# A change to a kernel

A Trainium2 kernel in raw Bass for eight cores. Each change is traced through the code before it is run; then its result is given, and at the end why.

## The inputs

From the reference program:

~~~python
kernel_name = 'mk_metaformer_d2_conv_nchw128_8f74b1'
~~~

The reference program's inputs, by name, type and shape, before any split over the cores:

~~~text
x: float32 [16, 128, 28, 28]
L0_conv_W: float32 [128, 128, 3, 3]
L0_ffn_sigma: float32 [16]
L0_ffn_phi: float32 [4096, 16]
L0_ffn_M_u: float32 [4, 3, 128, 128]
L0_ffn_M_phi_plus: float32 [4, 16, 128, 128]
L0_ffn_M_phi_minus: float32 [4, 16, 128, 128]
L0_ffn_log_weights: float32 [4]
L0_ffn_gumbel: float32 [4]
L1_conv_weights: float32 [128, 128, 3, 3]
L1_conv_bias: float32 [128]
L1_ffn_gate_w: float32 [64, 128]
L1_ffn_gate_b: float32 [64]
L1_ffn_weight1: float32 [64, 129, 512]
L1_ffn_weight2: float32 [64, 513, 128]
~~~

## The kernel

This version passes the check below. Parts that the changes do not touch are left out, as marked.

~~~python
from contextlib import ExitStack
import concourse.bass as bass
from concourse import mybir
F32 = mybir.dt.float32
BF16 = mybir.dt.bfloat16
ALU = mybir.AluOpType
ACT = mybir.ActivationFunctionType
AX_X = mybir.AxisListType.X
CORES = 8
IMAGES = 16
B, C, H, W = IMAGES // CORES, 128, 28, 28
T = H * W
# ... lines 13 to 22 left out
GROUPS = 4
# ... lines 24 to 37 left out
QUAD = 4
CHUNK_QUADS = (13, 12, 12, 12, 13, 12, 12, 12)
CHUNKS = len(CHUNK_QUADS)
ROW_GROUPS = (0, 1, 2, 3), (4, 5), (6,), (7,)
FMAX = QUAD * max(CHUNK_QUADS)
YB = 4
UC = 2 * 3 * B * 2 * QUAD
YR = 2 * B * 2 * QUAD
E, HID, O = 64, 512, 128
HC = HID // 128
TT, NT = 112, T // 112
EG = E // GROUPS
TE = 4
TSTEPS = EG // TE
W2_EARLY = 3
W2_LOADS = 2
W1_STEP = 2
W1_LOADS = EG // W1_STEP
W1_PARTS = (EG * (TSTEPS - 1) // TSTEPS, EG // TSTEPS)
def chunk_start(n):
    return QUAD * sum(CHUNK_QUADS[:n])
# ... lines 59 to 108 left out
    on = {(t.j, t.tap, g) for tiles in DISTANCE_STEPS[:PIECE_STEPS] for g, t in enumerate(tiles) if t.on_act}
# ... lines 110 to 208 left out
        over = m.sb("over", [128, PER_GROUP, TAPS, GROUPS])
# ... lines 210 to 238 left out
        combined, cut = m.sems("combined cut")
# ... lines 240 to 524 left out
def spectral_forward(nc, dram, const, gates, sp_, mat, mat_in, tab, tab_out, x, fp, parts_stored):
    PAD = N_LAG - 1
    wts, hard, sig = gates["wts"], gates["hard"], gates["sig"]
    with ExitStack() as ctx:
# ... lines 529 to 550 left out
        def bank(k, p, ri):
            src = fwd[k][2 * p + ri][:, 0:NF].rearrange("c (q f) -> c q f", f=QUAD)
            return src[:, :, :, None].to_broadcast([128, NF // QUAD, QUAD, 2 if p == 0 else 1])
# ... lines 554 to 678 left out
def banks_of(n):
    nq = CHUNK_QUADS[n]
    return [(y, min(GROUPS, nq - GROUPS * y)) for y in range(-(-nq // GROUPS))]
def store_rows(eng, dram, yc, n, y, quads, y_out):
    for f in range(QUAD):
        if quads == 1:
            own = yc[RG * f + f:RG * (f + 1):QUAD, y, 0:C]
        else:
            own = yc[f:RG * quads:QUAD, y, f * C:(f + 1) * C]
        eng.dma_start(dram["yt"][n, y, f, 0:YR // QUAD * quads], own).then_inc(y_out, 16)
def load_rows(eng, dram, ys, n, y_in):
# ... lines 690 to 692 left out
    for r in range(2):
        first = r * QUAD * nq
        eng.dma_start(ys[first:first + GROUPS * QUAD * full, n], rows[r, 0:GROUPS * QUAD * full]).then_inc(y_in, 16)
        if nq % GROUPS:
            first += GROUPS * QUAD * full
            eng.dma_start(ys[first:first + QUAD, n], rows[r, GROUPS * QUAD * full::GROUPS]).then_inc(y_in, 16)
def spectral_apply(nc, dram, sp_, mat, mat_in, tab, tab_out, gf1, ys, yc_last, idft, rows_in, late_out, idft_in):
# ... lines 700 to 703 left out
    with ExitStack() as ctx:
        m = Mem(nc, ctx, "bm")
        gf = [m.sb("gf0", [128, 2 * FMAX, C])[:], gf1]
        uc = m.sb("uc", [128, 2, FMAX // QUAD, UC])
# ... lines 708 to 716 left out
        def pieces(n):
            out = []
            for y, quads in banks_of(n):
# ... lines 720 to 733 left out
        def gather_rows(eng, group):
            for n in ROW_GROUPS[group]:
                for y, _ in banks_of(n):
                    eng.wait_ge(y_out[y], 16 * QUAD * (uses(n, y) + 1))
                load_rows(eng, dram, ys, n, rows_in[group])
        @block.sync
        def _(sp):
# ... lines 741 to 744 left out
            for n in range(CHUNKS - 1):
# ... lines 746 to 748 left out
                for y, quads in banks_of(n):
                    sp.wait_ge(y_dve if y % 2 else y_act, copies(n, y))
                    store_rows(sp, dram, yc, n, y, quads, y_out[y] if n < CHUNKS - 2 else late_out)
# ... lines 752 to 764 left out
        def _(pe):
            def make(s, q):
                n, odd = divmod(s, 2)
                nf, f0 = QUAD * CHUNK_QUADS[n], chunk_start(n)
# ... lines 769 to 778 left out
            def apply(s, y, quads, ri, columns):
                n, odd = divmod(s, 2)
                nf = QUAD * CHUNK_QUADS[n]
                table = uc[:, n % 2].rearrange("c q (t s) -> c q t s", t=2)
                matrices = by_column(odd, nf)
                first, last = columns.start == 0, quads == 1 or columns.stop == 512
# ... lines 785 to 794 left out
                for g in range(GROUPS):
                    quad = GROUPS * y + (0 if quads == 1 else g)
                    f = ri * nf + QUAD * quad
                    own = slice(f + g, f + g + 1) if quads == 1 else slice(f, f + QUAD)
                    wide = own.stop - own.start
                    mm = pe.matmul(yp[RG * g:RG * (g + 1), y, columns], table[:, quad, ri, YR // 2 * odd:YR // 2 * odd + YR],
                                   matrices[:, columns.start // wide:columns.stop // wide, own],
                                   start=(odd == 0 and ri == 0), stop=(odd == 1 and ri == 1 and last))
                if ri == 1 and last:
                    if (y, quads) == banks_of(n)[-1]:
# ... lines 805 to 809 left out
            for s in range(SETS):
                for q in range(NQ):
                    if s + 1 < SETS:
                        make(s + 1, q)
                    for *piece, steps in pieces(s // 2):
                        if steps == q + 1:
                            apply(s, *piece)
        def take(eng, copy, mine, g_taken, y_taken):
            def matrices(s, q):
                n, odd = divmod(s, 2)
                nf = QUAD * CHUNK_QUADS[n]
                if q == mine:
                    if s == 1:
                        eng.wait_ge(tab_out, 16 * (CHUNKS - 2))
                        eng.wait_ge(uc_copied, 2)
                    if s >= 2:
                        eng.wait_ge(applied, s - 1)
                eng.wait_ge(g_made, s * NQ + q + 1)
                out = by_column(odd, nf)[:, q * EQ:(q + 1) * EQ]
                copy(out, gp[:, q % GB, 0:EQ * 2 * nf].rearrange("p (e f) -> p e f", e=EQ)).then_inc(g_taken, 1)
            def results(n, y, quads):
                last = n == CHUNKS - 1
                if last:
                    eng.wait_ge(g_made, (SETS - 1) * NQ)
                elif uses(n, y):
                    eng.wait_ge(y_out[y], 16 * QUAD * uses(n, y))
                banks = banks_of(n)
                if (y, quads) == banks[-1]:
                    eng.wait_ge(applied, 2 * n + 2)
                else:
                    eng.wait_ge(y_made, sum(len(banks_of(i)) - 1 for i in range(n)) + y + 1)
                wide = 1 if quads == 1 else QUAD
                to, of = (t[:, y, 0:wide * C] for t in (yc_last if last else yc, yp))
                copy(to.rearrange("p (f e) -> p f e", f=wide), of.rearrange("p (e f) -> p f e", f=wide)).then_inc(y_taken, 1)
            for q in range(mine, NQ, 2):
                matrices(0, q)
            for s in range(SETS):
                n, odd = divmod(s, 2)
                mine_left = [(y, quads) for y, quads in banks_of(n) if odd and y % 2 == mine]
                for q in range(mine, NQ, 2):
                    if s + 1 < SETS:
                        matrices(s + 1, q)
                    if mine_left and q >= max(p[4] for p in pieces(n) if p[0] == mine_left[0][0]):
                        results(n, *mine_left.pop(0))
                for y, quads in mine_left:
                    results(n, y, quads)
        @block.scalar
        def _(act):
            take(act, lambda o, i: act.activation(o, i, ACT.Copy), 0, g_act, y_act)
        @block.vector
        def _(dve):
            take(dve, dve.tensor_copy, 1, g_dve, y_dve)
def load_experts(eng, dram, w1, w1_in, loads, first=0):
    for i in loads:
        to, of = ((i - n) * W1_STEP for n in (first, 0))
        eng.dma_start(w1[:, to:to + W1_STEP], dram["w1"][:, of:of + W1_STEP]).then_inc(w1_in[i], 16)
def inverse_and_conv(nc, dram, const, mask, x, ys, yc_last, idft, part, rows_in, late_out, idft_in, room, gate, gate_in,
                     w1a, w1b, w1_in, w2a, w2_in):
    with ExitStack() as ctx:
        m = Mem(nc, ctx, "cc")
        xpad = m.sb("xpad", [128, B, HP, WP])
        w = m.sb("w", [128, TAPS, C])
        bias = m.sb("bias", [128, 1])
        inv = m.banks("inv", 2 * B)
        norm = Norm(nc, ctx, "cn", const, 0, m.banks("stat", QUARTERS), quarter(x), frame_inner(xpad), room)
        acc = inv
        inv_ok, masked, last_out, restored, conv_ok, w_in, framed = m.sems("inv_ok masked last_out restored conv_ok w_in framed")
        last = CHUNKS - 1
        block = ctx.enter_context(nc.Block())
        def loads(n):
            return 2 * (1 + (CHUNK_QUADS[n] % GROUPS > 0))
        @block.sync
        def _(sp):
            sp.wait_ge(late_out, 16 * QUAD * len(banks_of(last - 1)))
            load_rows(sp, dram, ys, last - 1, rows_in[2])
            for y, quads in banks_of(last):
                store_rows(sp, dram, yc_last, last, y, quads, last_out)
            sp.wait_ge(last_out, 16 * QUAD * len(banks_of(last)))
            load_rows(sp, dram, ys, last, rows_in[3])
            sp.dma_start(w[:], dram["w_conv"]).then_inc(w_in, 16)
# ... lines 890 to 896 stand in the diff
            for i in range(W2_LOADS):
                sp.dma_start(w2a[:, i], dram["w2"][:, i]).then_inc(w2_in[i], 16)
        @block.gpsimd
        def _(pool):
            pool.memset(xpad[:, :, 0:HP:HP - 1, :], 0.0).then_inc(framed, 1)
            pool.memset(xpad[:, :, 1:H + 1, 0:WP:WP - 1], 0.0).then_inc(framed, 1)
        @block.tensor
        def _(pe):
            def back(k, p, n):
                used = 2 * QUAD * CHUNK_QUADS[n]
                return pe.matmul(inv[2 * k + p][:, 0:HALF], ys[0:used, n, B * p + k], idft[0:used, n, p],
                                 start=(n == 0), stop=(n == last))
            for group, chunks in enumerate(ROW_GROUPS):
                pe.wait_ge(rows_in[group], 16 * sum(loads(n) for n in chunks))
                for n in chunks:
                    pe.wait_ge(idft_in[n // (CHUNKS // 2)], 16)
                    for k in range(B):
                        for p in range(2):
                            mm = back(k, p, n)
                            if n == last:
                                mm.then_inc(inv_ok, 1)
            norm.pe_means(pe, [(restored, 2 * b + 2) for b in range(B)])
            norm.pe_variances(pe)
            norm.pe_spreads(pe)
            pe.wait_ge(w_in, 32)
            pe.wait_ge(framed, 2)
            for q in range(QUARTERS):
                b, h = divmod(q, 2)
                pe.wait_ge(norm.normed, 2 * b + 2)
                for tap in range(TAPS):
                    dy, dx = divmod(tap, 3)
                    r0 = h * ROWS + dy
                    mm = pe.matmul(acc[q][:, 0:HALF], w[:, tap], xpad[:, b, r0:r0 + ROWS, dx:dx + W],
                                   start=(tap == 0), stop=(tap == TAPS - 1))
# ... lines 931 to 936 stand in the diff
        def _(dve):
            for k in range(B):
                for p in range(2):
                    dve.wait_ge(inv_ok, 2 * k + p + 1)
                    dve.tensor_tensor(part[:, 2 * k + p], inv[2 * k + p][:, 0:HALF], mask[:, p:T:2], ALU.mult).then_inc(masked, 1)
                for p in range(2):
                    dve.wait_ge(masked, 2 * k + p + 1)
                    dve.tensor_tensor(x[:, k, p:T:2], x[:, k, p:T:2], part[:, 2 * k + p], ALU.add).then_inc(restored, 1)
            norm.dve_centre(dve)
            norm.dve_invert(dve)
            norm.dve_scale(dve)
            dve.wait_ge(w_in, 32)
            for q in range(QUARTERS):
                dve.wait_ge(conv_ok, q + 1)
                dve.scalar_tensor_tensor(quarter(x)(q), acc[q][:, 0:HALF], bias[:, 0:1], quarter(x)(q), ALU.add, ALU.add)
def layer1_route(nc, dram, const, x, probs, px, room, gate, gate_in, w2b, w2_in):
    with ExitStack() as ctx:
        m = Mem(nc, ctx, "cr")
        z = m.sb("z", [128, B, T])
        zt = m.sb("zt", [TT, B, NT, C])
        col = m.sb("col", [128, 4])
        top = m.sb("top", [128, 8])
        carry = m.sb("carry", [128, 2])
        turned = m.psum("turned", 4)
        lgp = m.banks("lgp", 2)
        sum_p = m.banks("sum", 1)[0]
        gw, gb = gate
        norm = Norm(nc, ctx, "ctn", const, 1, [turned[:, q] for q in range(QUARTERS)], quarter(x), lambda q: grid(quarter(z)(q)), room)
        lg, rest = (norm.sq.rearrange("p q t -> p (q t)")[:, i * T:(i + 1) * T] for i in range(2))
        pt = z[0:TT].rearrange("p b t -> p (b t)")[:, 0:NT * B * E].rearrange("p (i e) -> p i e", i=NT)
        logits_ok, biased, neg_ok, exp_ok, step, kept = m.sems("logits_ok biased neg_ok exp_ok step kept")
        turn_ok, turn_taken, summed, px_zero = m.sems("turn_ok turn_taken summed px_zero")
        pr = probs
        block = ctx.enter_context(nc.Block())
        @block.sync
        def _(sp):
            for i in range(2):
                if i == 1:
                    sp.wait_ge(norm.spread, QUARTERS)
                sp.dma_start(w2b[i], dram["w2"][:, W2_LOADS, :, i]).then_inc(w2_in[W2_LOADS + i], 16)
        @block.gpsimd
        def _(pool):
            pool.wait_ge(kept, 1)
            pool.memset(px[:], 0.0).then_inc(px_zero, 1)
        @block.tensor
        def _(pe):
            norm.pe_means(pe)
            norm.pe_variances(pe)
            norm.pe_spreads(pe)
            pe.wait_ge(gate_in, 32)
            pe.wait_ge(norm.normed, QUARTERS)
            for h in range(2):
                for k in range(B):
                    mm = pe.matmul(lgp[h][E * k:E * (k + 1), 0:HALF], gw, z[:, k, cols(h)], start=True, stop=True)
                mm.then_inc(logits_ok, 1)
            def turn(banks, source):
                for i in range(NT):
                    mm = pe.transpose(turned[0:TT, banks + i // 4, (i % 4) * C:(i % 4 + 1) * C], source[:, i * TT:(i + 1) * TT],
                                      const["ident"][:])
                mm.then_inc(turn_ok, 1)
            for k in range(B):
                turn(2 * k, z[:, k])
            hold_clock(pe, const, sum_p, HOLD_MAX)
            pe.wait_ge(kept, 1)
            pe.wait_ge(turn_taken, 1)
            turn(0, pr[:])
            hold_clock(pe, const, sum_p, HOLD_TURN)
            pe.wait_ge(turn_taken, 3)
            for k in range(B):
                for i in range(NT):
                    mm = pe.matmul(sum_p[:, E * k:E * (k + 1)], zt[:, k, i], pt[:, i, E * k:E * (k + 1)],
                                   start=(i == 0), stop=(i == NT - 1))
            mm.then_inc(summed, 1)
        @block.scalar
        def _(act):
            norm.act_squares(act)
            norm.act_roots(act)
            act.wait_ge(gate_in, 32)
            for h in range(2):
                act.wait_ge(logits_ok, h + 1)
# ... lines 1017 to 1054 left out
def layer1_experts(nc, dram, const, px, w1a, w1b, w1_in, w2a, w2b, w2_in, probs, x):
# ... lines 1056 to 1059 left out
    with ExitStack() as ctx:
# ... lines 1061 to 1077 left out
        later = w1a[:].rearrange("p e g h -> p (e g h)").rearrange("p (i g c n) -> p i g c n", g=GROUPS, c=HALF_C, n=TE * O)
        def w2(load, i):
# ... lines 1080 to 1084 left out
            return later[:, place, :, i], w1_in[place + (load == LOADS - 1 and i == 1)], 32
# ... lines 1086 to 1090 left out
        def _(sp):
            sp.dma_start(b1[:], dram["b1"]).then_inc(b1_in, 16)
            sp.dma_start(b2[:], dram["b2"]).then_inc(b2_in, 16)
            for load in range(W2_EARLY, LOADS):
                if load < LOADS - 1:
                    sp.wait_ge(w1_used, load - W2_EARLY + 1)
                    sp.dma_start(later[:, load - W2_EARLY], dram["w2"][:, load]).then_inc(w1_in[load - W2_EARLY], 16)
                else:
                    for i in range(HALF_C):
                        sp.wait_ge(w1_used, load - W2_EARLY + 1 + i)
                        sp.dma_start(later[:, load - W2_EARLY, :, i], dram["w2"][:, load, :, i]).then_inc(w1_in[load - W2_EARLY + i], 16)
# ... lines 1102 to 1112 left out
        def _(pe):
# ... lines 1114 to 1130 left out
            for e in range(EG):
                if e % W1_STEP == 0:
                    pe.wait_ge(w1_in[e // W1_STEP], 16)
                if e == TURN_AT:
                    turn(0)
                w1, at = (w1a, e) if e < W1_PARTS[0] else (w1b, e - W1_PARTS[0])
# ... lines 1137 to 1139 left out
                if e % W1_STEP == W1_STEP - 1:
# ... lines 1141 to 1172 left out
        def _(dve):
            dve.wait_ge(b1_in, 16)
            for half in range(2):
                dve.wait_ge(w1_used, (half + 1) * EG // 2 // W1_STEP)
# ... lines 1177 to 1188 left out
def build(nc, dram):
    with ExitStack() as ctx:
# ... lines 1191 to 1195 left out
        parts_stored, late_out = m.sems("parts_stored late_out")
# ... lines 1197 to 1199 left out
        w1_in = [m.sem(f"w1_in{i}") for i in range(W1_LOADS)]
# ... lines 1201 to 1209 left out
        sizes = (CHUNKS * 2 * B * C, B * T, len(banks_of(CHUNKS - 1)) * 512)
# ... lines 1211 to 1215 left out
        with ExitStack() as hats_ctx:
# ... lines 1217 to 1219 left out
            tab = gf1.rearrange("p f e -> p (f e)")[:, 0:NF // QUAD * UC].rearrange("p (q c) -> p q c", c=UC)
# ... lines 1221 to 1223 left out
            spectral_apply(nc, dram, sp_, mat, mat_in, tab, tab_out, gf1, ys, yc_last, idft, rows_in, late_out, idft_in)
        w1a = m.sb("w1a", [128, W1_PARTS[0], GROUPS, HID], side="right")
        w1b = odd.rearrange("p (e g h) -> p e g h", e=W1_PARTS[1], g=GROUPS)
# ... lines 1227 to 1231 left out
        inverse_and_conv(nc, dram, const, mask, x, ys, yc_last, idft, part, rows_in, late_out, idft_in, room, gate, gate_in,
                         w1a, w1b, w1_in, w2a, w2_in)
# ... lines 1234 to 1237 left out
        layer1_experts(nc, dram, const, px, w1a, w1b, w1_in, w2a, w2b, w2_in, probs, x)
def _transform_tables(np):
# ... lines 1240 to 1246 left out
    for n, nq in enumerate(CHUNK_QUADS):
        for i in range(nq):
            y, g = divmod(i, GROUPS)
            groups = min(GROUPS, max(CHUNK_QUADS) - GROUPS * y)
            for r, part in enumerate((re, im)):
                for k in range(QUAD):
                    row = r * QUAD * nq + GROUPS * QUAD * y + groups * k + g
                    inv[row, n] = part[:, chunk_start(n) + QUAD * i + k].reshape(HALF, 2).T * (2.0 / T)
# ... lines 1255 to 1285 left out
SCRATCH = {"utab": (CHUNKS, C, FMAX // QUAD, UC), "yt": (CHUNKS, YB, QUAD, YR // QUAD * GROUPS, C)}
PARTS = {"mat_parts": (SLOTS, K_F, 3, 2, MP), "hat_parts": (128, 3, NF)}
def kernel(**inputs):
# ... lines 1289 to 1293 left out
    dram = {k: nc.dram_tensor(f"in_{k}", a.shape, F32, kind="ExternalInput").ap() for k, a in shared.items()}
    dram["x"] = nc.dram_tensor("in_x", images[0].shape, F32, kind="ExternalInput").ap()
    dram |= {k: nc.dram_tensor(f"scratch_{k}", shape, F32).ap() for k, shape in SCRATCH.items()}
    dram |= {k: nc.dram_tensor(f"scratch_{k}", shape, BF16).ap() for k, shape in PARTS.items()}
    dram["out"] = nc.dram_tensor("out", (C, B, T), F32, kind="ExternalOutput").ap()
# ... lines 1299 to 1303 left out
~~~

## The check

Each version is built for the chip and then run in the instruction-level simulator with its race detector on. The run must end, and the outputs must be finite and agree with the reference within bounds. A version can fail by a data race, a semaphore race, a deadlock, NaN or inf, wrong values, a read of memory that it has not written, or a refusal by the build. The simulator fills memory that was never written with NaN and refuses most reads of bytes that still belong to an earlier tile. The race detector takes semaphore waits and drains, with what follows from them, as order. Queue order serves between TensorE's matmuls and transposes, except in the row-tile case below; on another engine it does not order a compute instruction's write after an earlier compute instruction's read, whatever the distance. It also counts as data races, when nothing orders them, two engines on one PSUM bank and 32-partition quadrant, reads included; two matmuls from different row tiles of one tiling mode into one bank and quadrant; and two Pool instructions in which different Q7 cores both read or both write the same 16 partitions, the cores being counted from each operand's start partition. A wait on an engine's compute instruction covers its earlier compute instructions. Most reads of SBUF or PSUM bytes last written under another tensor's name are refused, padding included.

## Change 1, to the kernel above

~~~diff
--- before.py
+++ after.py
@@ -890,7 +890,6 @@
             sp.dma_start(bias[:], dram["b_conv"]).then_inc(w_in, 16)
             for dst, name in zip(gate, ("gate_w", "gate_b")):
                 sp.dma_start(dst, dram[name]).then_inc(gate_in, 16)
-            load_experts(sp, dram, w1a, w1_in, range(W1_PARTS[0] // W1_STEP))
             sp.wait_ge(inv_ok, 2 * B)
             load_experts(sp, dram, w1b, w1_in, range(W1_PARTS[0] // W1_STEP, W1_LOADS), W1_PARTS[0] // W1_STEP)
             sp.wait_ge(restored, 2 * B)
@@ -931,6 +930,8 @@
                 mm.then_inc(conv_ok, 1)
         @block.scalar
         def _(act):
+            act.wait_ge(late_out, 16 * QUAD * len(banks_of(last - 1)))
+            load_experts(act, dram, w1a, w1_in, range(W1_PARTS[0] // W1_STEP))
             norm.act_squares(act)
             norm.act_roots(act)
         @block.vector
~~~

### Trace

1. The diff has two hunks.
 - Hunk 1, sync queue of `inverse_and_conv`: removes `load_experts(sp, dram, w1a, w1_in, range(W1_PARTS[0] // W1_STEP))`, which touches `w1a` and `w1_in[0..5]`.
 - Hunk 2, scalar queue of the same block: adds `act.wait_ge(late_out, ...)` and the same loads issued by `act`, ahead of `norm.act_squares` and `norm.act_roots`.

2. Constants. EG = 64 // 4 = 16 and TSTEPS = 16 // 4 = 4, so W1_PARTS = (12, 4) and W1_LOADS = 8. The moved range is 0..5. Trip 0 writes `w1a[:, 0:2]` from `dram["w1"][:, 0:2]` into `w1_in[0]`; trip 3 covers 6:8; trip 5 covers 10:12, the end of `w1a`. With `first=0`, `to` equals `of`. The indices are unchanged and in bounds, and tensor sizes do not change.

3. Removal from sync. Before the old line, that queue had waited on `late_out` and on `last_out`, and had issued the row loads and the `w`, `bias` and gate loads. After it comes `sp.wait_ge(inv_ok, 2 * B)`, then the `w1b` loads 6 and 7. Does anything left on sync lose a wait? The removed line held no wait, so the `w1b` loads still follow both `last_out` and `inv_ok` = 4.

4. Legality. The DMA skill page names SP and ACT as the HWDGE issuers; a plain fp32 DRAM-to-SBUF copy with no cast is allowed from ACT. Each load has 128 partitions of 2·4·512·4 = 16 KiB, far below the descriptor limit.

5. Can the new wait be met? `late_out` receives the stores where `n < CHUNKS - 2` is false. The loop is `range(CHUNKS - 1)`, so only n = 6 counts. CHUNK_QUADS[6] = 12 gives 3 banks, 4 stores each, 16 apiece: 192. The wait is 16·4·3 = 192. Those stores were issued by sync in the previous block and depend on nothing in this one. Two engines waiting on the same final value is no conflict, and no printed line adds to `late_out` afterwards. No hang here.

6. What old bytes may lie under `w1a`? It is allocated after `hats_ctx` and after `spectral_apply` closes, so freed tensors such as `gf0`, `uc` and `yc` may be beneath. Is ACT ordered after the compute that used them? In this block Pool memsets `xpad` with no wait, and sync stores `yc_last` after only `late_out`, which says nothing of the last copies. Passing code of this form indicates that the end of a block orders the engines. ACT takes part as sync does. The allocation and block-end code themselves are left out.

7. DMAs in flight across that boundary are the sharper question. `yc` is read by the chunk stores. Chunk 6 is closed by the new `late_out` wait at its full count. Chunks 0 to 5 use `y_out[y]`; `gather_rows` waits `16 * QUAD * (uses(n, y) + 1)` for row groups (0..3) and (4, 5). Groups 0 and 1 are not gathered in the inverse block, so their gather belongs to the earlier one, though its call lines are left out. The DMA skill page says the full increment means that all data landed, and every one of these waits is on a full count.

8. Table stores from `tab`, which sits in `gf1`, use `tab_out`; `take` waits 16·6 = 96 at s = 1 on both copy engines, inside the earlier block. That source is quiet.

9. Does the lost `last_out` order matter to `w1a`? Its stores read `yc_last`, which is passed into this very block and is still live when `w1a` is allocated, as are `ys`, `idft` and `part`. A separate live tensor does not share bytes with `w1a`. The regions carved near `odd` concern `w1b`, whose place on sync stays.

10. Semaphores. `w1_in[0]` now takes 16 from ACT's queue and later 16 from sync for `later[:, 0]`. That second load waits `w1_used` ≥ 1, which follows PE's `wait_ge(w1_in[0], 16)`; the last, split load waits one step more for its second half. So no increment from sync can help meet the wait of 16, and per-load semaphores keep separate copies apart.

11. Neighbours on ACT: `act_squares` and `act_roots` come after the issues and touch norm buffers, not `w1a`. The first readers of `w1a` are PE matmuls, each pair of experts behind `w1_in[e // 2]` ≥ 16.

12. Forecast: the riskiest access is ACT's early write into `w1a` over bytes of the old `yc`; `act.wait_ge(late_out, 16 * QUAD * len(banks_of(last - 1)))` closes it. The remaining doubt is the left-out allocation lines. A pass is expected.

Verdict before the run: it passes the check (chance of passing: 84 in 100).

### Result

The version passed the check. It also gave the right result on a Trainium2 chip.

## Why change 1 passed

A near version failed with a data race:

~~~text
RaceCondition: Single-core race (core 0)
WRITE(k_w1a) without proper synchronization with prior op READ(bm_yc) that updates k_late_out to 16, but this WRITE only waited on k_late_out >= 0. Both are SDMA packets (numbered per (queue, engine) ring, over the whole run, in the order their producers registered them): prior is packets on HWDGE queue of SP (qSPDynamicHW) engines 0,1,2,3,4,5,6,7,8,9,10,11,12,13,14,15 (#132 on engine 0); current is packets on HWDGE queue of Activation (qActDynamicHW) engines 0,1,2,3,4,5,6,7,8,9,10,11,12,13,14,15 (#15 on engine 0): different DMA queues, and nothing but a waited semaphore orders packets across  [cut]
[cut]
~~~

From that version to this one:

~~~diff
--- before.py
+++ after.py
@@ -931,4 +931,5 @@
         @block.scalar
         def _(act):
+            act.wait_ge(late_out, 16 * QUAD * len(banks_of(last - 1)))
             load_experts(act, dram, w1a, w1_in, range(W1_PARTS[0] // W1_STEP))
             norm.act_squares(act)
~~~

The easiest place to break was the first write into `w1a`. That tensor is allocated after `spectral_apply` has closed, and the near version's message shows that its bytes overlap those of `yc` (named `bm_yc`). The chunk 6 stores read `yc` by DMA and increment `late_out`; the block they were issued in does not wait for them.

On the sync queue the loads stood behind `sp.wait_ge(late_out, 16 * QUAD * len(banks_of(last - 1)))`, which closed this. Moved to ACT they lose that order, since the other queue's wait does not hold ACT. The added line `act.wait_ge(late_out, 16 * QUAD * len(banks_of(last - 1)))` restores it: chunk 6 has 12 quads, so 3 banks of 4 stores at 16 each, 192 in all, the whole count.

The near version differs only by lacking that line. Its message names exactly this pair, `WRITE(k_w1a)` on the Activation queue against `READ(bm_yc)` on the SP queue, having "only waited on k_late_out >= 0". The DMA skill page supplies the rule: to order a DMA behind an earlier one, the issuing engine waits for the earlier one's completion semaphore at its full increment before it issues the dependent DMA.

The trace in hindsight. The forecast was right. Step 7 decided it, with the 192 counted in step 5: the stores still in flight across the block's end are chunk 6's, and the new wait takes their full count. The near version's message confirms that `w1a` overlaps `yc`, which step 6 could only suppose. Step 6 rested on the left-out allocation and on a guess that a block's end orders the engines. Step 7 placed the gather of row groups 0 and 1 in the earlier block without printed calls. The pass leaves no race reported at either place in the simulator, and the right result was also seen on the chip.

To carry over. When a DMA load moves to another engine's queue, list the waits that stood before it on the old queue, and check that the new queue waits for the full count of every earlier DMA still reading the reused bytes.
